# A change to a kernel

A Trainium2 kernel in Tile for eight cores. Each change is traced through the code before it is run; then its result is given, and at the end why.

## The inputs

From the reference program:

~~~python
kernel_name = 'mk_decoder_preln_d1_seqx_r4_a8357d'
~~~

The reference program's inputs, by name, type and shape, before any split over the cores:

~~~text
x: bfloat16 [32, 100, 256]
ctx_768: bfloat16 [32, 361, 192]
L0_attn_mu_x: bfloat16 [256]
L0_attn_W_x1: bfloat16 [160, 256]
L0_attn_W_x2: bfloat16 [256, 160]
L0_attn_x_bias: bfloat16 [5, 256]
L0_attn_W_r: bfloat16 [128, 256]
L0_attn_W_k: bfloat16 [128, 256]
L0_attn_W_v: bfloat16 [256, 256]
L0_attn_W_g: bfloat16 [256, 256]
L0_attn_A_w: bfloat16 [64, 256]
L0_attn_B_w: bfloat16 [128, 64]
L0_attn_b_w: bfloat16 [128]
L0_attn_bonus: bfloat16 [4, 32]
L0_attn_gn_weight: bfloat16 [256]
L0_attn_gn_bias: bfloat16 [256]
L0_attn_W_o: bfloat16 [256, 256]
L0_xattn_Wq: bfloat16 [256, 256]
L0_xattn_bq: bfloat16 [256]
L0_xattn_Wk: bfloat16 [192, 256]
L0_xattn_bk: bfloat16 [256]
L0_xattn_Wv: bfloat16 [192, 256]
L0_xattn_bv: bfloat16 [256]
L0_xattn_Wo: bfloat16 [256, 256]
L0_xattn_bo: bfloat16 [256]
L0_ffn_Wr: bfloat16 [8, 256]
L0_ffn_W1: bfloat16 [8, 1024, 256]
L0_ffn_W2: bfloat16 [8, 256, 512]
~~~

## The kernel

This version passes the check below. Parts that the changes do not touch are left out, as marked.

~~~python
import numpy as np
import ml_dtypes
import concourse.bass as bass
import concourse.tile as tile
from concourse import mybir
BF = mybir.dt.bfloat16
F32 = mybir.dt.float32
U16 = mybir.dt.uint16
ALU = mybir.AluOpType
ACT = mybir.ActivationFunctionType
AX = mybir.AxisListType
NB, T, D = 4, 100, 256
NT = NB * T
NKV = 361
KT = [(0, 128), (128, 128), (256, 105)]
LV = [128, 64, 32, 16, 8, 4]
def input_shard_spec():
    ax = ("core_a", "core_b", "hbm")
    return {"x": (ax, None, None), "ctx_768": (ax, None, None)}
def _decay_matrix():
    m = np.zeros((128, len(LV) * T), np.float32)
    for l, blk in enumerate(LV):
        c = blk // 2
        for t in range(T):
            mid = (t // blk) * blk + c
            if t >= mid:
                m[mid:t, l * T + t] = -1.0
            else:
                m[t + 1:min(mid, T), l * T + t] = -1.0
    return m.astype(ml_dtypes.bfloat16)
def _masks():
    s = (np.arange(128) % 32)[:, None]
    t = np.arange(32)[None, :]
    out = []
    for blk in (16, 8, 4):
        c = blk // 2
        out.append((s // blk == t // blk) & (s % blk < c) & (t % blk >= c))
    out.append((s // 2 == t // 2) & (s <= t))
    m = np.stack(out, 1)
    return m.reshape(128, 4 * 32)
# ... lines 41 to 70 left out
    return a.reshape([int(np.prod([size[t] for t in g])) for g in r])
class VT:
    n = 0
    def __init__(self, pool, shape, dt, name, tag, bufs, psum):
        self.pool, self.shape, self.dt, self.name, self.tag, self.bufs, self.psum = pool, list(shape), dt, name, tag, bufs, psum
        self.F = int(np.prod(shape[1:]))
        self.idx = np.arange(shape[0] * self.F, dtype=np.int32).reshape(shape)
        self.acc, self.real, self.ops, self.live = [], None, [], False
        VT.n += 1
        self.order = VT.n
    def __getitem__(self, k):
        return FA(self, [], self.idx, self.dt)[k]
    def get(self):
        if self.real is None:
            self.real = self.pool.tile(self.shape, self.dt, name=self.name, tag=self.tag, bufs=self.bufs)
        return self.real
class FA:
    def __init__(self, vt, chain, idx, dt):
        self.vt, self.chain, self.idx, self.dt = vt, chain, idx, dt
    @property
    def shape(self):
        return self.idx.shape
    def _mk(self, c, idx, dt=None):
        return FA(self.vt, self.chain + [c], idx, dt or self.dt)
    def __getitem__(self, k):
        return self._mk(lambda a: a[k], self.idx[k])
    def rearrange(self, p, **kw):
        return self._mk(lambda a: a.rearrange(p, **kw), _rearr(self.idx, p, kw))
    def unsqueeze(self, d):
        return self._mk(lambda a: a.unsqueeze(d), np.expand_dims(self.idx, d))
    def broadcast_to(self, s):
        return self._mk(lambda a: a.broadcast_to(s), np.broadcast_to(self.idx, s))
    def bitcast(self, dt):
        return self._mk(lambda a: a.bitcast(dt), self.idx, dt)
    def get(self):
        a = self.vt.get()
        for c in self.chain:
            a = c(a)
        return a
    def region(self):
        v, F = self.idx, self.vt.F
        p0, p1 = int(v.flat[0]) // F, int(v[-1].flat[0]) // F
        m = np.zeros(F, bool)
        m[v[0].ravel() % F] = True
        return p0, p1, int.from_bytes(np.packbits(m).tobytes(), "big")
    def free(self):
        return int(np.prod(self.idx.shape[1:]))
class Pool_:
    def __init__(self, pool, bufs, psum=False):
        self.pool, self.bufs, self.psum = pool, bufs, psum
    def tile(self, shape, dt, name=None, tag=None, bufs=None):
        return VT(self.pool, shape, dt, name, tag or name, bufs or self.bufs, self.psum)
class Op:
    pass
class Rec:
    def __init__(self, tc, handles):
        self.tc, self.ops, self.last, self.brk, self.bias, self.handles = tc, [], None, False, 0, handles
    def eng(self, key):
        return _Eng(self, key, self.handles[key])
    def copy(self, out, in_):
        n = out.free()
        def fn(use):
            if use == "S":
                self.handles["S"].copy(out=out.get(), in_=in_.get())
            else:
                self.handles["V"].tensor_copy(out=out.get(), in_=in_.get())
        self.add("V", fn, [in_], [out], 66.0 + n / 0.96, 70.0, alts={"V": 66.0 + n / 0.96, "S": 60.0 + n / 1.2})
    def collective(self, every, mine):
        def fn(use):
            ev, mg = every[:].get(), mine.get()
            with self.tc.collective(replica_groups=[list(range(8))], shared_outs=[ev], sems=1) as cc:
                (recv,) = cc.sems
                cc.remote_dma_broadcast_einops(ev, mg, remote_sem=recv, repeat="R p f -> S p R f")
                cc.wait_inc(recv, 16, acquire=[ev])
        self.add("G", fn, [mine], [every[:]], 1000.0, 4000.0)
    def add(self, key, fn, reads, writes, cost, lat, dma=False, tab=None, alts=None, peorder=False):
        o = None
        if key == "PE" and self.last is not None and self.last.key == "PE" and not self.brk:
# ... lines 149 to 155 left out
        o.fns.append(fn)
        o.cost += cost
        for isw, lst in ((False, reads), (True, writes)):
            for a in lst:
                p0, p1, m = a.region()
                t = a.vt
                for (po, pw, q0, q1, pm) in t.acc:
                    if po is not o and (isw or pw) and ((q0 <= p1 and p0 <= q1 and pm & m) or (t.psum and isw and pw and key == "PE")):
                        o.deps.add(po)
                t.acc.append((o, isw, p0, p1, m))
                if o not in t.ops:
                    t.ops.append(o)
                o.tiles.add(t)
        return o
    def split(self):
        self.brk = True
    def run(self, gap=60.0):
        ops = self.ops
# ... lines 174 to 177 left out
        for o in reversed(ops):
            o.lvl = o.cost + o.lat + max([s.lvl for s in succ[o]], default=0.0)
        nd = {o: len(o.deps) for o in ops}
        ready = {o: 0.0 for o in ops}
        avail = [o for o in ops if nd[o] == 0]
        free = {}
        tabs = None
        live = {}
        rem = {}
        for o in ops:
            for t in o.tiles:
                rem[t] = rem.get(t, 0) + 1
        pend = {}
        order = []
# ... lines 192 to 195 left out
        for k in pools:
            pools[k].sort(key=lambda t: t.order)
        slotfree = {k: [0.0] * v[0].bufs for k, v in pools.items()}
        while avail:
            best = None
            for o in avail:
                r = ready[o]
                newt = [t for t in o.tiles if not t.live]
                ok = True
                need = {}
                for t in newt:
                    k = self.slot_key(t)
                    need.setdefault(k, []).append(t)
                for k, ts in need.items():
                    f = sorted(slotfree[k])
                    old = next((t for t in pools[k] if not t.live), None)
                    res = 0 if old in ts else self.reserve(k)
                    if len(f) < len(ts) + res:
                        ok = False
                        break
                    r = max(r, f[len(ts) - 1])
                if not ok:
                    continue
                for key in ([o.key] if not o.alts else o.alts):
                    c = o.cost if not o.alts else o.alts[key]
                    s = max(r, free.get(key, 0.0))
                    if key == "S" and o.tab and o.tab != tabs:
                        s += 1300.0
                    sc = (s // gap, o.bias - o.lvl, s + c)
                    if best is None or sc < best[0]:
                        best = (sc, o, key, s, c, need)
            if best is None:
                raise RuntimeError("stuck: " + repr([(o.n, o.key) for o in avail[:10]]))
            _, o, key, s, c, need = best
            for k, ts in need.items():
                slotfree[k].sort()
                for t in ts:
                    slotfree[k].pop(0)
                    t.live = True
            if key == "S" and o.tab:
                tabs = o.tab
            free[key] = s + c
            o.use = key
            o.t0 = s
            end = s + c + o.lat
            avail.remove(o)
            order.append(o)
            for t in o.tiles:
                rem[t] -= 1
# ... lines 245 to 248 left out
            for q in succ[o]:
                same = (q.key == o.key == "PE")
                ready[q] = max(ready[q], s + c if same else end)
                nd[q] -= 1
                if nd[q] == 0:
                    avail.append(q)
        assert len(order) == len(ops), (len(order), len(ops))
        self.span = max(o.t0 for o in order)
        with self.tc.manual_schedule():
            for o in order:
                for f in o.fns:
                    f(o.use)
    def slot_key(self, t):
        return t.tag
    def reserve(self, k):
        return 4 if k == "p1" else 0
def _g(a):
    return a.get() if isinstance(a, FA) else a
class _Eng:
    def __init__(self, rec, key, handle):
        self.rec, self.key, self.h = rec, key, handle
    def __getattr__(self, name):
        def call(*args, **kw):
            return self.rec_op(name, args, kw)
        return call
    def rec_op(self, name, args, kw):
        pos = list(args)
        W, R = [], []
        allk = dict(kw)
        first = True
        for a in pos:
            if isinstance(a, FA):
                (W if first else R).append(a)
            first = False
        for k, a in allk.items():
            if isinstance(a, FA):
                (W if k == "out" else R).append(a)
        if name == "copy_predicated":
            R.append(allk["out"])
        key, h = self.key, self.h
        o = W[0] if W else None
        n = max([a.free() for a in W + R]) if W + R else 0
# ... lines 291 to 299 left out
        elif key == "PE":
# ... lines 301 to 305 left out
            if "tile_position" in kw:
                cost = max(7.0, n * 0.52 / 4)
            lat = 170.0
        elif key == "S":
            cost, lat = (60.0 if ps else 100.0) + n / 1.2, 90.0
            f = pos[2] if name == "activation" else None
            tab = "silu" if f == ACT.Silu else ("exp" if f in (ACT.Exp, ACT.Square) else None)
        elif key == "V":
            rate = 0.96
            if not ps and name in ("tensor_copy", "tensor_scalar", "memset"):
                rate *= 4 if b16 else 2
            elif not ps and name == "tensor_tensor" and b16:
                rate *= 2
            cost, lat = 66.0 + n / rate, 60.0
        else:
            if name == "memset":
                cost, lat = 40.0 + n * 0.84, 60.0
            else:
                cost, lat = 200.0 + n * 2.5, 60.0
        def fn(use):
            getattr(h, name)(*[_g(a) for a in pos], **{k: _g(a) for k, a in kw.items()})
        return self.rec.add(key, fn, R, W, cost, lat, dma=dma, tab=tab, alts=alts)
def kernel(tc, ins, outs):
    nc = tc.nc
    out = outs[0]
    rec = Rec(tc, {"V": nc.vector, "S": nc.scalar, "G": nc.gpsimd, "PE": nc.tensor, "SP": nc.sync})
    V, S, G, PE, SY = (rec.eng(k) for k in ("V", "S", "G", "PE", "SP"))
    cp = lambda out, in_: rec.copy(out, in_)
    NL = len(LV) * T
    eye = np.eye(128, dtype=np.float32)
    hm = np.zeros((128, 2), np.float32)
    hm[:, 0] = ((np.arange(128) // 16) % 2 == 0) * 0.25
    hm[:, 1] = ((np.arange(128) // 16) % 2 == 1) * 0.25
    CC = 128 + 128 + 2 + NL
    const_d = nc.inline_tensor(np.concatenate([eye, _masks().astype(np.float32), hm, _decay_matrix().astype(np.float32)], 1)
                               .astype(ml_dtypes.bfloat16), name="c_all")
    with tc.tile_pool(name="w", bufs=1) as wp_, tc.tile_pool(name="a", bufs=1) as aa_, \
            tc.tile_pool(name="r", bufs=2) as rp_, \
            tc.tile_pool(name="ps", bufs=8, space=bass.MemoryType.PSUM) as pp_:
        wp, ap_, rp, pp = Pool_(wp_, 1), Pool_(aa_, 1), Pool_(rp_, 2), Pool_(pp_, 8, True)
        def ps(dt=F32, name="pt"):
            return pp.tile([128, 512 if dt == F32 else 1024], dt, tag="p1", name=name)
        mul = lambda o, a, b: V.tensor_tensor(out=o, in0=a, in1=b, op=ALU.mult)
        mhalf = wp.tile([T, 8], F32, name="mhalf")
        V.memset(mhalf[:], -0.5)
        x_sb = wp.tile([T, NB, D], BF, name="x_sb")
        xv = ins["x"].rearrange("b t c -> t b c")
        cst = wp.tile([128, CC], BF, name="cst")
        vrow = wp.tile([32, 128], BF, name="vrow")
        V.memset(vrow[:], 0.0)
        wx2n = wp.tile([128, 2, 160], BF, name="wx2n")
        bwn = wp.tile([128, 64], BF, name="bwn")
        bwT = wp.tile([65, 128], BF, name="bwT")
        ctx_n = wp.tile([128, NB, 3, 192], BF, name="ctx_n")
        wk1 = wp.tile([128, D], BF, name="wk1")
        wk2 = wp.tile([65, D], BF, name="wk2")
        wv1 = wp.tile([128, D], BF, name="wv1")
        wv2 = wp.tile([65, D], BF, name="wv2")
        wq = wp.tile([128, 2, D], BF, name="wq")
        wo = wp.tile([128, 2, D], BF, name="wo")
        bo = wp.tile([T, D], BF, name="bo")
        wrn = wp.tile([8, D], BF, name="wrn")
        ident = cst[:, 0:128]
        maskb = cst[:, 128:256].rearrange("p (l t) -> p l t", l=4)
        maski = maskb.bitcast(U16)
        decay = cst[:, 258:258 + NL]
        r2 = lambda k: ins[k].rearrange("(k p) -> k p", p=128)
        row = lambda k: ins[k].rearrange("(o c) -> o c", o=1)
        def tload(name, rows, cols, src=None):
            t = wp.tile([128, cols // 128, rows], BF, name="T" + name)
            SY.dma_start_transpose(out=t[:], in_=ins[name][:, :] if src is None else src)
            return t
        if True:
            SY.dma_start(out=x_sb[:], in_=xv)
            wx1T = tload("L0_attn_W_x1", 160, 256)
            wx2T = tload("L0_attn_W_x2", 256, 128, src=ins["L0_attn_W_x2"][:, 0:128])
            awT = tload("L0_attn_A_w", 64, 256)
            wrT = tload("L0_attn_W_r", 128, 256)
# ... lines 384 to 388 left out
            SY.dma_start(out=wo[:], in_=ins["L0_xattn_Wo"].rearrange("(k p) c -> p k c", p=128))
            SY.dma_start(out=bo[:], in_=row("L0_xattn_bo").broadcast_to([T, D]))
            SY.dma_start(out=wrn[:], in_=ins["L0_ffn_Wr"][:, :])
            W1T, W2T = [], []
            for e in range(8):
                t1 = wp.tile([128, 2, 1024], BF, name="W1T%d" % e)
                SY.dma_start_transpose(out=t1[:], in_=ins["L0_ffn_W1"][e])
                W1T.append(t1)
                t2 = wp.tile([128, 4, 256], BF, name="W2T%d" % e)
                SY.dma_start_transpose(out=t2[:], in_=ins["L0_ffn_W2"][e])
                W2T.append(t2)
        S.dma_start(out=cst[:], in_=const_d[:, :])
        S.dma_start(out=wx2n[:], in_=ins["L0_attn_W_x2"].rearrange("(k p) c -> p k c", p=128))
        S.dma_start(out=bwn[:], in_=ins["L0_attn_B_w"][:, :])
        for i in range(2):
            S.dma_start(out=ctx_n[:, :, i, :], in_=ins["ctx_768"][:, i * 128:(i + 1) * 128, :].rearrange("b p c -> p b c"))
        xT = wp.tile([128, 2, NB, T + 1], BF, name="xT")
        V.memset(xT[:, :, :, 0:1], 0.0)
        KQ = wp.tile([128, 2, 2, 7, 2, 128], BF, name="KQ")
        ones = wp.tile([128, 32], BF, name="ones")
        V.memset(ones[:], 1.0)
        ctxT1 = wp.tile([128, NB, NKV], BF, name="ctxT1")
        ctxT2 = wp.tile([65, NB, NKV], BF, name="ctxT2")
        V.memset(ctxT2[64:65, :, :], 1.0)
        wt = wp.tile([65, NT], BF, name="wt")
        V.memset(wt[64:65, :], 1.0)
        mine = wp.tile([128, NB * D], BF, name="mine")
        def ln_stats(src, g):
            st = rp.tile([T, 2, 6], F32, name="st")
            mv = rp.tile([T, 2, 2], F32, name="mv")
            rs = rp.tile([T, 2], F32, name="rs")
            for j in range(2):
                V.bn_stats(out=st[:, j, :], in_=src[:, 2 * g + j, :])
                V.bn_aggr(out=mv[:, j, :], in_=st[:, j, :])
            V.tensor_scalar(out=rs[:], in0=mv[:, :, 1], scalar1=1e-5, scalar2=None, op0=ALU.add)
            G.tensor_tensor(out=rs[:], in0=rs[:], in1=mhalf[:, 0:2], op=ALU.pow)
            return mv, rs
        def ln_T(src, g, dst, off, mv, rs, tagn):
            xn = rp.tile([T, 2, D], BF, name="xn")
            for j in range(2):
                V.tensor_scalar(out=xn[:, j, :], in0=src[:, 2 * g + j, :], scalar1=mv[:, j, 0:1], scalar2=rs[:, j:j + 1],
                                op0=ALU.subtract, op1=ALU.mult)
            pt = ps(BF)
            for k in range(2):
                for j in range(2):
                    c = (2 * k + j) * T
                    PE.transpose(pt[:, c:c + T], xn[:, j, k * 128:(k + 1) * 128], ident[0:T, 0:T])
            cp(out=dst[:, :, 2 * g:2 * g + 2, off:off + T], in_=pt[:, 0:4 * T].rearrange("p (k b t) -> p k b t", k=2, b=2))
        st1 = []
        if True:
# ... lines 439 to 446 left out
            st1.append(ln_stats(x_sb, 1))
            G.dma_start(out=ctx_n[0:105, :, 2, :], in_=ins["ctx_768"][:, 256:361, :].rearrange("b p c -> p b c"))
            for w1_, w2_, n, bn in ((wk1, wk2, "L0_xattn_Wk", "L0_xattn_bk"), (wv1, wv2, "L0_xattn_Wv", "L0_xattn_bv")):
                G.dma_start(out=w1_[:], in_=ins[n][0:128, :])
                G.dma_start(out=w2_[0:64, :], in_=ins[n][128:192, :])
                G.dma_start(out=w2_[64:65, :], in_=row(bn))
            G.memset(KQ[:, 0], 0.0)
            G.memset(KQ[:, 1], 0.0)
            G.memset(mine[96:128, :], 0.0)
        ln_T(x_sb, 0, xT, 1, *st1[0], "1")
        vec = wp.tile([128, 32], F32, name="vec")
        hmask = wp.tile([128, 2], F32, name="hmask")
        gnh = wp.tile([128, 4], F32, name="gnh")
        wx2Tb = wp.tile([32, 256], BF, name="wx2Tb")
        wrt = wp.tile([128, 2, 8], BF, name="wrt")
        sel = wp.tile([8, 8, 128], BF, name="sel")
        pv = ps(BF)
        PE.transpose(pv[:, 0:32], vrow[:, :], ident[0:32, 0:32])
        cp(out=vec[:], in_=pv[:, 0:32])
        pw = ps(BF)
        for k in range(2):
            PE.transpose(pw[0:32, k * 128:(k + 1) * 128], wx2n[:, k, 128:160], ident)
        PE.transpose(pw[0:64, 256:384], bwn[:, :], ident)
        cp(out=wx2Tb[:], in_=pw[0:32, 0:256])
        cp(out=bwT[0:64, :], in_=pw[0:64, 256:384])
        V.tensor_copy(out=hmask[:], in_=cst[:, 256:258])
        V.tensor_scalar(out=gnh[:], in0=vec[:, 13:17], scalar1=0.5, scalar2=None, op0=ALU.mult)
        wmu = wp.tile([128, 2, 160], BF, name="wmu")
        wmm = wp.tile([128, 2, 160], BF, name="wmm")
        for k in range(2):
            V.tensor_scalar(out=wmu[:, k, :], in0=wx1T[:, k, :], scalar1=vec[:, k:k + 1], scalar2=None, op0=ALU.mult)
        V.tensor_tensor(out=wmm[:], in0=wx1T[:], in1=wmu[:], op=ALU.subtract)
        vs = wp.tile([128, 2, 4], F32, name="vs")
        wvc = wp.tile([128, 2, 256], BF, name="wvc")
        A = ap_.tile([T, 4, NB, T], BF, name="A")
        x1 = ap_.tile([T, NB, D], F32, name="x1")
        x1b = ap_.tile([T, NB, D], F32, name="x1b")
        h4 = lambda a: a.rearrange("p k (h v) -> p k h v", h=4)
        def phase1(g):
            KS, QS = KQ[:, g, 0], KQ[:, g, 1]
# ... lines 487 to 490 left out
            delta = rp.tile([128, 2, 200], BF, name="delta")
# ... lines 492 to 500 left out
            z0 = rp.tile([128, 200], BF, name="z0")
            z1 = rp.tile([32, 200], BF, name="z1")
# ... lines 503 to 505 left out
            def mixed(n):
# ... lines 507 to 513 left out
                t = rp.tile([128, 2, 200], BF, name="dm%d" % n)
# ... lines 515 to 518 left out
            def proj_T(outp, wT, n, c0, cn):
                i = 0
                for k in range(2):
                    for rhs in (x0(k), v3(dm[n][:, k, :])):
                        PE.matmul(outp, wT[:, k, c0:c0 + cn], rhs, start=(i == 0), stop=(i == 3))
                        i += 1
# ... lines 525 to 533 left out
            w_sb = rp.tile([T, 2, 128], BF, name="w_sb")
# ... lines 535 to 538 left out
            E = rp.tile([128, 6, 2, T], BF, name="E")
# ... lines 540 to 544 left out
            qk = rp.tile([128, 2, 2, T], BF, name="qk")
# ... lines 546 to 574 left out
            v_sb = rp.tile([T, 2, D], BF, name="v_sb")
            cp(out=v_sb[:].rearrange("p b c -> p (b c)"), in_=vp[0:T, :])
            mixed(4)
            gp = ps()
            for m in range(2):
                proj_T(gp[:, m * 200:m * 200 + 200], wgT, 4, m * 128, 128)
            sg = rp.tile([128, 400], BF, name="sg")
            th = rp.tile([128, 400], BF, name="th")
            S.activation(th[:], gp[:, 0:400], ACT.Tanh, scale=0.5)
            V.scalar_tensor_tensor(out=sg[:], in0=th[:], scalar=1.0, in1=gp[:, 0:400], op0=ALU.add, op1=ALU.mult)
            on = rp.tile([T, 2, D], BF, name="on")
            pts = [ps() for h in range(4)]
            hs = lambda h: slice(32 * h, 32 * h + 32)
            for j in range(2):
                for h in range(4):
                    PE.matmul(pts[h][0:T, j * T:(j + 1) * T], KS[hs(h), 0, j, 0:T], QS[hs(h), 0, j, 0:T],
                              start=(j == 0), stop=False, tile_position=(32 * h, 0), skip_group_check=True)
            for j in range(2):
                for r, c, w in ((0, 32, 32), (64, 96, 4)):
                    for h in range(4):
                        PE.matmul(pts[h][r:r + 32, j * T + c:j * T + c + w], KS[hs(h), 1, j, r:r + 32], QS[hs(h), 1, j, c:c + w],
                                  start=False, stop=False, tile_position=(32 * h, r), skip_group_check=True)
                for i in range(3):
                    for h in range(4):
                        PE.matmul(pts[h][32 * i:32 * i + 32, j * T + 32 * i:j * T + 32 * i + 32], KS[hs(h), 2, j, 32 * i:32 * i + 32],
                                  QS[hs(h), 2, j, 32 * i:32 * i + 32],
                                  start=False, stop=True, tile_position=(32 * h, 32 * i), skip_group_check=True)
                for lv in range(4):
                    for i in range(4):
                        for h in range(4):
                            c = 200 + lv * 64 + j * 32
                            PE.matmul(pts[h][32 * i:32 * i + 32, c:c + 32], KS[hs(h), 3 + lv, j, 32 * i:32 * i + 32],
                                      QS[hs(h), 3 + lv, j, 32 * i:32 * i + 32],
                                      start=False, stop=True, tile_position=(32 * h, 32 * i), skip_group_check=True)
            Dg = rp.tile([128, 4, 2, 32], BF, name="Dg")
            for h in range(4):
                cp(out=A[:, h, b0:b0 + 2, :], in_=pts[h][0:T, 0:2 * T].rearrange("p (b t) -> p b t", b=2))
                for lv in range(4):
                    src = pts[h][:, 200 + lv * 64:264 + lv * 64].rearrange("p (b t) -> p b t", b=2)
                    mk = (maskb if lv == 0 else maski)[:, lv, :].unsqueeze(1).broadcast_to([128, 2, 32])
                    if lv == 0:
                        V.tensor_tensor(out=Dg[:, h], in0=src, in1=mk, op=ALU.mult)
                    else:
                        V.copy_predicated(out=Dg[:, h], mask=mk, data=src)
            for i in range(4):
                n = 32 if i < 3 else 4
                av = A[32 * i:32 * i + n, :, b0:b0 + 2, 32 * i:32 * i + n]
                V.tensor_tensor(out=av, in0=av, in1=Dg[32 * i:32 * i + n, :, :, 0:n], op=ALU.add)
            op_ = ps()
            for j in range(2):
                for h in range(4):
                    PE.matmul(op_[0:T, j * 256 + 64 * h:j * 256 + 64 * h + 64], A[:, h, b0 + j, :], v_sb[:, j, 64 * h:64 * h + 64],
                              start=True, stop=True)
            sq = rp.tile([T, 512], F32, name="sq", bufs=1)
            S.activation(sq[:], op_[0:T, :], ACT.Square)
            var = rp.tile([T, 8], F32, name="var")
            V.tensor_reduce(out=var[:], in_=sq[:].rearrange("p (h v) -> p h v", v=64), axis=AX.X, op=ALU.add)
            V.tensor_scalar(out=var[:], in0=var[:], scalar1=1.0 / 64, scalar2=1e-5, op0=ALU.mult, op1=ALU.add)
            G.tensor_tensor(out=var[:], in0=var[:], in1=mhalf[:], op=ALU.pow)
            V.tensor_tensor(out=on[:].rearrange("p b (h v) -> p (b h) v", h=4), in0=op_[0:T, :].rearrange("p (h v) -> p h v", v=64),
                            in1=var[:].unsqueeze(2).broadcast_to([T, 8, 64]), op=ALU.mult)
            ot = ps(BF)
            for m in range(2):
# ... lines 638 to 640 left out
            ao = rp.tile([128, 2, 200], BF, name="ao")
            for m in range(2):
                V.tensor_scalar(out=ao[:, m, :], in0=ot[:, m * 200:m * 200 + 200], scalar1=gnh[:, m:m + 1], scalar2=gnh[:, 2 + m:3 + m],
                                op0=ALU.mult, op1=ALU.add)
                mul(ao[:, m, :], ao[:, m, :], sg[:, m * 200:m * 200 + 200])
            xp = ps()
            for j in range(2):
# ... lines 648 to 652 left out
        kT = ap_.tile([128, 2, NB, NKV], BF, name="kT")
        v2 = ap_.tile([128, NB, 3, D], BF, name="v2")
        def kvprep(b):
            ct = ps(BF)
            for i, (o, n) in enumerate(KT):
                PE.transpose(ct[:, o:o + n], ctx_n[0:n, b, i, 0:128], ident[0:n, 0:n])
                PE.transpose(ct[0:64, 384 + o:384 + o + n], ctx_n[0:n, b, i, 128:192], ident[0:n, 0:n])
            cp(out=ctxT1[:, b, :], in_=ct[:, 0:NKV])
            cp(out=ctxT2[0:64, b, :], in_=ct[0:64, 384:384 + NKV])
            for m in range(2):
                kp = ps()
                PE.matmul(kp[:, 0:NKV], wk1[:, m * 128:(m + 1) * 128], ctxT1[:, b, :], start=True, stop=False)
                PE.matmul(kp[:, 0:NKV], wk2[:, m * 128:(m + 1) * 128], ctxT2[:, b, :], start=False, stop=True)
                if m == 0:
                    cp(out=kT[:, m, b, :], in_=kp[:, 0:NKV])
                else:
                    cp(out=kT[:, m, b, :], in_=kp[:, 0:NKV])
            va, vb = ps(), ps()
            for i, (o, n) in enumerate(KT):
                vv = va[0:n, i * 256:i * 256 + 256] if i < 2 else vb[0:n, 0:256]
                PE.matmul(vv, ctxT1[:, b, o:o + n], wv1[:], start=True, stop=False)
                PE.matmul(vv, ctxT2[:, b, o:o + n], wv2[:], start=False, stop=True)
            cp(out=v2[:, b, 0:2, :].rearrange("p a c -> p (a c)"), in_=va[:, :])
            cp(out=v2[0:105, b, 2, :], in_=vb[0:105, 0:256])
        woj = wp.tile([128, 2, 2, D], BF, name="woj")
        def wo_prep():
            for m in range(2):
                for j in range(2):
                    V.tensor_scalar(out=woj[:, m, j, :], in0=wo[:, m, :], scalar1=hmask[:, j:j + 1], scalar2=4.0, op0=ALU.mult, op1=ALU.mult)
            pr = ps(BF)
            for k in range(2):
                PE.transpose(pr[:, 8 * k:8 * k + 8], wrn[:, k * 128:(k + 1) * 128], ident[0:8, 0:8])
            cp(out=wrt[:].rearrange("p a b -> p (a b)"), in_=pr[:, 0:16])
            V.tensor_copy(out=sel[:], in_=ident[0:8, 0:8].unsqueeze(2).broadcast_to([8, 8, 128]))
        x2T = ap_.tile([128, 2, NB, T], BF, name="x2T")
        x2 = ap_.tile([T, NB, D], F32, name="x2")
        def phase2(g):
            mv, rs = ln_stats(x1, g)
            ln_T(x1, g, x2T, 0, mv, rs, "2")
            Q2 = rp.tile([128, 2, 2, 200], BF, name="Q2")
            qp = ps()
            for m in range(2):
                for k in range(2):
                    PE.matmul(qp[:, m * 200:m * 200 + 200], wq[:, k, m * 128:(m + 1) * 128], x2T[:, k, 2 * g:2 * g + 2, :],
                              start=(k == 0), stop=(k == 1))
                for j in range(2):
                    V.tensor_scalar(out=Q2[:, m, j, :], in0=qp[:, m * 200:m * 200 + 200], scalar1=vec[:, 17 + m:18 + m],
                                    scalar2=hmask[:, j:j + 1], op0=ALU.add, op1=ALU.mult)
            steps = [(j, i) for j in range(2) for i in range(3)]
            Ps, avs = {}, {}
            def scores(j, i):
                b = 2 * g + j
                o, n = KT[i]
                P = rp.tile([128, 4, 2, 200], BF, name="P", bufs=3)
                Ps[j, i] = P
                scs = [ps() for _ in range(4)]
                for m in range(2):
                    for gi in range(4):
                        PE.matmul(scs[gi][0:n, m * 200:(m + 1) * 200], kT[32 * gi:32 * gi + 32, m, b, o:o + n],
                                  Q2[32 * gi:32 * gi + 32, m, :, j * T:(j + 1) * T], start=True, stop=True, tile_position=(32 * gi, 0))
                for gi in range(4):
                    S.activation(P[0:n, gi].rearrange("p m c -> p (m c)"), scs[gi][0:n, 0:400], ACT.Exp)
            def pv_(j, i):
                b = 2 * g + j
                o, n = KT[i]
                if i == 0:
                    avs[j] = (ps(), ps())
                av, sm = avs[j]
                P = Ps.pop((j, i))
                for m in range(2):
                    for dst, w in ((av, None), (sm, ones)):
                        for gi in range(4):
                            lhs = v2[0:n, b, i, 128 * m + 32 * gi:128 * m + 32 * gi + 32] if w is None else w[0:n, :]
                            PE.matmul(dst[32 * gi:32 * gi + 32, m * 200:(m + 1) * 200], lhs, P[0:n, gi, m, :],
                                      start=(i == 0 and m == 0), stop=(i == 2), tile_position=(0, 32 * gi), skip_group_check=True)
                if i == 2:
                    R = rp.tile([128, 400], F32, name="R", bufs=1)
                    V.reciprocal(out=R[:], in_=sm[:, 0:400])
                    TT = rp.tile([128, 2, 2, T], BF, name="TT")
                    mul(TT[:].rearrange("p m j t -> p (m j t)"), av[:, 0:400], R[:])
                    yp = ps()
                    n_ = 0
                    for m in range(2):
                        for jj in range(2):
                            PE.matmul(yp[0:T, 0:256], TT[:, m, jj, :], woj[:, m, jj, :], start=(n_ == 0), stop=(n_ == 3))
                            n_ += 1
                    V.tensor_tensor(out=x2[:, b, :], in0=yp[0:T, 0:256], in1=x1b[:, b, :], op=ALU.add)
            for n_, st_ in enumerate(steps):
                scores(*st_)
                if n_ > 0:
                    pv_(*steps[n_ - 1])
            pv_(*steps[-1])
        x3T = ap_.tile([128, 2, NB, T], BF, name="x3T")
        everys = [ap_.tile([128, 8, 2 * D], BF, name="every%d" % g) for g in range(2)]
        def phase3(g):
            mv, rs = ln_stats(x2, g)
            ln_T(x2, g, x3T, 0, mv, rs, "3")
            lp = ps()
            for j in range(2):
                for k in range(2):
                    PE.matmul(lp[0:T, j * 8:(j + 1) * 8], x3T[:, k, 2 * g + j, :], wrt[:, k, :], start=(k == 0), stop=(k == 1))
            lg = rp.tile([T, 2, 8], F32, name="lg")
            cp(out=lg[:].rearrange("p b e -> p (b e)"), in_=lp[0:T, 0:16])
            mx = rp.tile([T, 2, 8], F32, name="mx")
            for j in range(2):
                V.max(out=mx[:, j, :], in_=lg[:, j, :])
            ex = rp.tile([T, 2, 8], F32, name="ex")
            V.tensor_tensor(out=ex[:], in0=lg[:], in1=mx[:, :, 0:1].broadcast_to([T, 2, 8]), op=ALU.subtract)
            S.activation(ex[:], ex[:], ACT.Exp)
            ge = rp.tile([T, 2, 8], F32, name="ge")
            V.tensor_tensor(out=ge[:], in0=lg[:], in1=mx[:, :, 1:2].broadcast_to([T, 2, 8]), op=ALU.is_ge)
            V.tensor_tensor(out=ge[:], in0=ge[:], in1=ex[:], op=ALU.mult)
            dd = rp.tile([T, 2], F32, name="dd")
            V.tensor_reduce(out=dd[:], in_=ge[:], axis=AX.X, op=ALU.add)
            V.reciprocal(out=dd[:], in_=dd[:])
            gt = rp.tile([T, 2, 8], BF, name="gt")
            V.tensor_tensor(out=gt[:], in0=ge[:], in1=dd[:].unsqueeze(2).broadcast_to([T, 2, 8]), op=ALU.mult)
            gtp = ps(BF)
            for j in range(2):
                PE.transpose(gtp[0:8, j * T:(j + 1) * T], gt[:, j, :], ident[0:T, 0:T])
            gT = rp.tile([8, 200], BF, name="gT")
            cp(out=gT[:], in_=gtp[0:8, 0:200])
            GB = rp.tile([128, 8, 200], BF, name="GB", bufs=1)
            for e2 in range(4):
                gb = ps()
                for j in range(2):
                    PE.matmul(gb[:, j * 200:j * 200 + 200], sel[:, 2 * e2 + j, :], gT[:], start=True, stop=True)
                cp(out=GB[:, 2 * e2:2 * e2 + 2, :].rearrange("p e t -> p (e t)"), in_=gb[:, 0:400])
            x3 = lambda k: x3T[:, k, 2 * g:2 * g + 2, :].rearrange("p b t -> p (b t)")
            acc = ps(name="acc")
            for e in range(8):
                xg = rp.tile([128, 2, 200], BF, name="xg", bufs=3)
                (V if e < 2 else G).tensor_tensor(out=xg[:], in0=x3T[:, :, 2 * g:2 * g + 2, :].rearrange("p k b t -> p k (b t)"),
                                in1=GB[:, e, :].unsqueeze(1).broadcast_to([128, 2, 200]), op=ALU.mult)
                at = rp.tile([128, 4, 200], BF, name="at", bufs=2)
                for f2 in range(2):
                    hg, hv = ps(), ps()
                    for fi in range(2):
                        f = 2 * f2 + fi
                        for k in range(2):
                            PE.matmul(hg[:, fi * 200:fi * 200 + 200], W1T[e][:, k, 512 + f * 128:640 + f * 128], x3(k), start=(k == 0), stop=(k == 1))
                    for fi in range(2):
                        f = 2 * f2 + fi
                        for k in range(2):
                            PE.matmul(hv[:, fi * 200:fi * 200 + 200], W1T[e][:, k, f * 128:128 + f * 128], xg[:, k, :], start=(k == 0), stop=(k == 1))
                    si = rp.tile([128, 400], BF, name="si", bufs=3)
                    S.activation(si[:], hg[:, 0:400], ACT.Silu)
                    V.tensor_tensor(out=at[:, 2 * f2:2 * f2 + 2, :].rearrange("p f t -> p (f t)"), in0=hv[:, 0:400], in1=si[:], op=ALU.mult)
                for f in range(4):
                    for m in range(2):
                        PE.matmul(acc[:, m * 200:m * 200 + 200], W2T[e][:, f, m * 128:(m + 1) * 128], at[:, f, :],
                                  start=(e == 0 and f == 0 and m == 0), stop=(e == 7 and f == 3), skip_group_check=True)
            yT = rp.tile([128, 2, 200], BF, name="yT")
            cp(out=yT[:, 0, :], in_=acc[:, 0:200])
            cp(out=yT[:, 1, :], in_=acc[:, 200:400])
            yt = ps(BF)
            for j in range(2):
                for m in range(2):
                    PE.transpose(yt[0:T, j * 256 + m * 128:j * 256 + m * 128 + 128], yT[:, m, j * T:(j + 1) * T], ident)
            mg = mine[:, g * 512:(g + 1) * 512]
            V.tensor_tensor(out=mg[0:T, :], in0=yt[0:T, 0:512], in1=x2[:, 2 * g:2 * g + 2, :].rearrange("p b c -> p (b c)"), op=ALU.add)
            ev = everys[g]
            rec.collective(ev, mg)
            ov = out.rearrange("(r b) t c -> t r b c", r=8)
            for j in range(2):
                (SY if j == 0 else S).dma_start(out=ov[:, :, 2 * g + j, :], in_=ev[0:T, :, j * D:(j + 1) * D])
        phase1(0)
        kvprep(0)
        kvprep(1)
        wo_prep()
        ln_T(x_sb, 1, xT, 1, *st1[1], "1")
        phase1(1)
        kvprep(2)
        kvprep(3)
        phase2(0)
        phase2(1)
        phase3(0)
        phase3(1)
        rec.run()
~~~

## The check

Each version is built for the chip and then run in the instruction-level simulator with its race detector on. The run must end, and the outputs must be finite and agree with the reference within bounds. A version can fail by a data race, a semaphore race, a deadlock, NaN or inf, wrong values, a read of memory that it has not written, or a refusal by the build. The simulator fills memory that was never written with NaN and refuses most reads of bytes that still belong to an earlier tile. Tile gives a tile its slot at its first write; tiles of one tag take their slots in the order in which the code first writes them, while other ready work may be reordered; a deadlock over slots is found when the kernel is built.

## Change 1, to the kernel above

~~~diff
--- before.py
+++ after.py
@@ -182,7 +182,7 @@
         avail = [o for o in ops if nd[o] == 0]
         free = {}
         tabs = None
-        live = {}
+        cols = {}
         rem = {}
         for o in ops:
             for t in o.tiles:
@@ -219,6 +219,8 @@
                 for key in ([o.key] if not o.alts else o.alts):
                     c = o.cost if not o.alts else o.alts[key]
                     s = max(r, free.get(key, 0.0))
+                    if key == "PE" and cols.get(int(s // 3413) - 1, 0) < 3060:
+                        c = c * 1.62
                     if key == "S" and o.tab and o.tab != tabs:
                         s += 1300.0
                     sc = (s // gap, o.bias - o.lvl, s + c)
@@ -235,6 +237,8 @@
             if key == "S" and o.tab:
                 tabs = o.tab
             free[key] = s + c
+            if key == "PE":
+                cols[int(s // 3413)] = cols.get(int(s // 3413), 0) + o.cost / 0.52
             o.use = key
             o.t0 = s
             end = s + c + o.lat
@@ -254,7 +258,7 @@
                     avail.append(q)
         assert len(order) == len(ops), (len(order), len(ops))
         self.span = max(o.t0 for o in order)
-        with self.tc.manual_schedule():
+        with self.tc.nc.allow_low_precision(reason="bf16 operands of the next matmul"), self.tc.manual_schedule():
             for o in order:
                 for f in o.fns:
                     f(o.use)
@@ -336,8 +340,10 @@
     hm = np.zeros((128, 2), np.float32)
     hm[:, 0] = ((np.arange(128) // 16) % 2 == 0) * 0.25
     hm[:, 1] = ((np.arange(128) // 16) % 2 == 1) * 0.25
-    CC = 128 + 128 + 2 + NL
-    const_d = nc.inline_tensor(np.concatenate([eye, _masks().astype(np.float32), hm, _decay_matrix().astype(np.float32)], 1)
+    CC = 128 + 128 + 2 + NL + 16
+    one_d = nc.inline_tensor(np.ones((1, NB * NKV), np.float32).astype(ml_dtypes.bfloat16), name="c_one")
+    const_d = nc.inline_tensor(np.concatenate([eye, _masks().astype(np.float32), hm, _decay_matrix().astype(np.float32),
+                                           np.eye(4, dtype=np.float32).reshape(1, 16).repeat(128, 0)], 1)
                                .astype(ml_dtypes.bfloat16), name="c_all")
     with tc.tile_pool(name="w", bufs=1) as wp_, tc.tile_pool(name="a", bufs=1) as aa_, \
             tc.tile_pool(name="r", bufs=2) as rp_, \
@@ -405,13 +411,17 @@
         xT = wp.tile([128, 2, NB, T + 1], BF, name="xT")
         V.memset(xT[:, :, :, 0:1], 0.0)
         KQ = wp.tile([128, 2, 2, 7, 2, 128], BF, name="KQ")
-        ones = wp.tile([128, 32], BF, name="ones")
-        V.memset(ones[:], 1.0)
+        ind = wp.tile([128, 4, 32], BF, name="ind")
+        V.tensor_copy(out=ind[:].rearrange("p c (a b) -> p c a b", b=4), in_=cst[:, 858:874].rearrange("p (c b) -> p c b", b=4).unsqueeze(2).broadcast_to([128, 4, 8, 4]))
+        SB = wp.tile([128, 4, 128], BF, name="SB")
+        for c in range(4):
+            G.tensor_copy(out=SB[:, c].rearrange("p (g r) -> p g r", r=32),
+                          in_=cst[:, 0:128].rearrange("p (g r) -> p g r", r=32)[:, :, c:c + 1].broadcast_to([128, 4, 32]))
         ctxT1 = wp.tile([128, NB, NKV], BF, name="ctxT1")
         ctxT2 = wp.tile([65, NB, NKV], BF, name="ctxT2")
-        V.memset(ctxT2[64:65, :, :], 1.0)
+        S.dma_start(out=ctxT2[64:65, :, :].rearrange("p b k -> p (b k)"), in_=one_d[:, :])
         wt = wp.tile([65, NT], BF, name="wt")
-        V.memset(wt[64:65, :], 1.0)
+        S.dma_start(out=wt[64:65, :], in_=one_d[:, 0:NT])
         mine = wp.tile([128, NB * D], BF, name="mine")
         def ln_stats(src, g):
             st = rp.tile([T, 2, 6], F32, name="st")
@@ -450,8 +460,11 @@
                 G.dma_start(out=w1_[:], in_=ins[n][0:128, :])
                 G.dma_start(out=w2_[0:64, :], in_=ins[n][128:192, :])
                 G.dma_start(out=w2_[64:65, :], in_=row(bn))
-            G.memset(KQ[:, 0], 0.0)
-            G.memset(KQ[:, 1], 0.0)
+            for g in range(2):
+                G.memset(KQ[:, g, 0, 0, :, 64:T], 0.0)
+                G.memset(KQ[:, g, 1, 0, :, 0:64], 0.0)
+                G.memset(KQ[:, g, :, 2, :, 0:96], 0.0)
+                G.memset(KQ[:, g, 1, 3:7, :, T:128], 0.0)
             G.memset(mine[96:128, :], 0.0)
         ln_T(x_sb, 0, xT, 1, *st1[0], "1")
         vec = wp.tile([128, 32], F32, name="vec")
@@ -601,21 +614,22 @@
                                   start=False, stop=True, tile_position=(32 * h, 32 * i), skip_group_check=True)
                 for lv in range(4):
                     for i in range(4):
+                        w = 32 if i < 3 else 4
                         for h in range(4):
                             c = 200 + lv * 64 + j * 32
-                            PE.matmul(pts[h][32 * i:32 * i + 32, c:c + 32], KS[hs(h), 3 + lv, j, 32 * i:32 * i + 32],
+                            PE.matmul(pts[h][32 * i:32 * i + w, c:c + 32], KS[hs(h), 3 + lv, j, 32 * i:32 * i + w],
                                       QS[hs(h), 3 + lv, j, 32 * i:32 * i + 32],
                                       start=False, stop=True, tile_position=(32 * h, 32 * i), skip_group_check=True)
             Dg = rp.tile([128, 4, 2, 32], BF, name="Dg")
             for h in range(4):
-                cp(out=A[:, h, b0:b0 + 2, :], in_=pts[h][0:T, 0:2 * T].rearrange("p (b t) -> p b t", b=2))
+                cp(A[:, h, b0:b0 + 2, :], pts[h][0:T, 0:2 * T].rearrange("p (b t) -> p b t", b=2))
                 for lv in range(4):
-                    src = pts[h][:, 200 + lv * 64:264 + lv * 64].rearrange("p (b t) -> p b t", b=2)
-                    mk = (maskb if lv == 0 else maski)[:, lv, :].unsqueeze(1).broadcast_to([128, 2, 32])
+                    src = pts[h][0:T, 200 + lv * 64:264 + lv * 64].rearrange("p (b t) -> p b t", b=2)
+                    mk = (maskb if lv == 0 else maski)[0:T, lv, :].unsqueeze(1).broadcast_to([T, 2, 32])
                     if lv == 0:
-                        V.tensor_tensor(out=Dg[:, h], in0=src, in1=mk, op=ALU.mult)
+                        V.tensor_tensor(out=Dg[0:T, h], in0=src, in1=mk, op=ALU.mult)
                     else:
-                        V.copy_predicated(out=Dg[:, h], mask=mk, data=src)
+                        V.copy_predicated(out=Dg[0:T, h], mask=mk, data=src)
             for i in range(4):
                 n = 32 if i < 3 else 4
                 av = A[32 * i:32 * i + n, :, b0:b0 + 2, 32 * i:32 * i + n]
@@ -703,7 +717,7 @@
             def scores(j, i):
                 b = 2 * g + j
                 o, n = KT[i]
-                P = rp.tile([128, 4, 2, 200], BF, name="P", bufs=3)
+                P = rp.tile([128, 4, 2, 200], BF, name="P", bufs=4)
                 Ps[j, i] = P
                 scs = [ps() for _ in range(4)]
                 for m in range(2):
@@ -720,16 +734,22 @@
                 av, sm = avs[j]
                 P = Ps.pop((j, i))
                 for m in range(2):
-                    for dst, w in ((av, None), (sm, ones)):
-                        for gi in range(4):
-                            lhs = v2[0:n, b, i, 128 * m + 32 * gi:128 * m + 32 * gi + 32] if w is None else w[0:n, :]
-                            PE.matmul(dst[32 * gi:32 * gi + 32, m * 200:(m + 1) * 200], lhs, P[0:n, gi, m, :],
-                                      start=(i == 0 and m == 0), stop=(i == 2), tile_position=(0, 32 * gi), skip_group_check=True)
+                    for gi in range(4):
+                        PE.matmul(av[32 * gi:32 * gi + 32, m * 200:(m + 1) * 200], v2[0:n, b, i, 128 * m + 32 * gi:128 * m + 32 * gi + 32],
+                                  P[0:n, gi, m, :], start=(i == 0 and m == 0), stop=(i == 2), tile_position=(0, 32 * gi), skip_group_check=True)
+                for c in range(4):
+                    for gi in range(4):
+                        PE.matmul(sm[32 * gi:32 * gi + 32, 0:T], ind[0:n, c, :], P[0:n, gi, c // 2, (c % 2) * T:(c % 2) * T + T],
+                                  start=(i == 0 and c == 0), stop=(i == 2 and c == 3), tile_position=(0, 32 * gi), skip_group_check=True)
                 if i == 2:
-                    R = rp.tile([128, 400], F32, name="R", bufs=1)
-                    V.reciprocal(out=R[:], in_=sm[:, 0:400])
+                    R = rp.tile([128, T], BF, name="R")
+                    V.reciprocal(out=R[:], in_=sm[:, 0:T])
+                    for c in range(4):
+                        PE.matmul(sm[:, T + c * T:2 * T + c * T], SB[:, c, :], R[:], start=True, stop=True, skip_group_check=True)
+                    avs_ = rp.tile([128, 400], BF, name="avs")
+                    cp(avs_[:], av[:, 0:400])
                     TT = rp.tile([128, 2, 2, T], BF, name="TT")
-                    mul(TT[:].rearrange("p m j t -> p (m j t)"), av[:, 0:400], R[:])
+                    mul(TT[:].rearrange("p m j t -> p (m j t)"), sm[:, T:5 * T], avs_[:])
                     yp = ps()
                     n_ = 0
                     for m in range(2):
@@ -756,23 +776,21 @@
             mx = rp.tile([T, 2, 8], F32, name="mx")
             for j in range(2):
                 V.max(out=mx[:, j, :], in_=lg[:, j, :])
+            ms = rp.tile([T, 2], F32, name="ms")
+            V.tensor_tensor(out=ms[:], in0=mx[:, :, 0], in1=mx[:, :, 1], op=ALU.add)
             ex = rp.tile([T, 2, 8], F32, name="ex")
-            V.tensor_tensor(out=ex[:], in0=lg[:], in1=mx[:, :, 0:1].broadcast_to([T, 2, 8]), op=ALU.subtract)
-            S.activation(ex[:], ex[:], ACT.Exp)
+            V.scalar_tensor_tensor(out=ex[:], in0=ms[:].unsqueeze(2).broadcast_to([T, 2, 8]), scalar=-0.5, in1=lg[:], op0=ALU.mult, op1=ALU.add)
+            S.activation(ex[:], ex[:], ACT.Tanh)
             ge = rp.tile([T, 2, 8], F32, name="ge")
             V.tensor_tensor(out=ge[:], in0=lg[:], in1=mx[:, :, 1:2].broadcast_to([T, 2, 8]), op=ALU.is_ge)
-            V.tensor_tensor(out=ge[:], in0=ge[:], in1=ex[:], op=ALU.mult)
-            dd = rp.tile([T, 2], F32, name="dd")
-            V.tensor_reduce(out=dd[:], in_=ge[:], axis=AX.X, op=ALU.add)
-            V.reciprocal(out=dd[:], in_=dd[:])
             gt = rp.tile([T, 2, 8], BF, name="gt")
-            V.tensor_tensor(out=gt[:], in0=ge[:], in1=dd[:].unsqueeze(2).broadcast_to([T, 2, 8]), op=ALU.mult)
+            V.scalar_tensor_tensor(out=gt[:], in0=ex[:], scalar=1.0, in1=ge[:], op0=ALU.add, op1=ALU.mult)
             gtp = ps(BF)
             for j in range(2):
                 PE.transpose(gtp[0:8, j * T:(j + 1) * T], gt[:, j, :], ident[0:T, 0:T])
             gT = rp.tile([8, 200], BF, name="gT")
-            cp(out=gT[:], in_=gtp[0:8, 0:200])
-            GB = rp.tile([128, 8, 200], BF, name="GB", bufs=1)
+            V.tensor_scalar(out=gT[:], in0=gtp[0:8, 0:200], scalar1=0.5, scalar2=None, op0=ALU.mult)
+            GB = rp.tile([128, 8, 200], BF, name="GB", tag="P", bufs=4)
             for e2 in range(4):
                 gb = ps()
                 for j in range(2):
@@ -782,9 +800,9 @@
             acc = ps(name="acc")
             for e in range(8):
                 xg = rp.tile([128, 2, 200], BF, name="xg", bufs=3)
-                (V if e < 2 else G).tensor_tensor(out=xg[:], in0=x3T[:, :, 2 * g:2 * g + 2, :].rearrange("p k b t -> p k (b t)"),
+                (V if e % 4 == 0 else G).tensor_tensor(out=xg[:], in0=x3T[:, :, 2 * g:2 * g + 2, :].rearrange("p k b t -> p k (b t)"),
                                 in1=GB[:, e, :].unsqueeze(1).broadcast_to([128, 2, 200]), op=ALU.mult)
-                at = rp.tile([128, 4, 200], BF, name="at", bufs=2)
+                at = rp.tile([128, 4, 200], BF, name="at", tag="E")
                 for f2 in range(2):
                     hg, hv = ps(), ps()
                     for fi in range(2):
@@ -817,15 +835,21 @@
             for j in range(2):
                 (SY if j == 0 else S).dma_start(out=ov[:, :, 2 * g + j, :], in_=ev[0:T, :, j * D:(j + 1) * D])
         phase1(0)
+        rec.bias = 4000
         kvprep(0)
         kvprep(1)
         wo_prep()
+        rec.bias = 12000
         ln_T(x_sb, 1, xT, 1, *st1[1], "1")
         phase1(1)
         kvprep(2)
         kvprep(3)
+        rec.bias = 0
         phase2(0)
+        rec.bias = 12000
         phase2(1)
+        rec.bias = 0
         phase3(0)
+        rec.bias = 12000
         phase3(1)
         rec.run()
~~~

### Trace

1. The hunks, in the diff's order.
 - `run`: `live = {}` becomes `cols = {}`. A PE candidate costs 1.62 times more when the previous 3413 ns window was light, and `cols` is updated on issue.
 - Emission is wrapped in `allow_low_precision`.
 - Constants: `CC` grows by 16 and `one_d` [1, 1444] is new.
 - `ones` is replaced by `ind` [128,4,32] and `SB` [128,4,128]. Row 64 of `ctxT2` and `wt` now comes by DMA.
 - `KQ`: two full memsets become partial ones.
 - Phase 1: the last row block has `w = 4`; `Dg` and its sources stop at row T.
 - Phase 2: `P` has 4 slots; sums go to `sm[:, 0:T]`; `R` is bf16 [128,100]; `SB` matmuls write `sm[:, T:5T]`; tile `avs` is new.
 - Phase 3: gates come from Tanh; `GB` uses tag `P`; `at` uses tag `E`; `xg` is split differently.
 - `rec.bias` takes 4000, 12000 and 0.

2. Constants. Widths are 128+128+2+600 = 858, plus 16 = 874 = `CC`. `np.eye(4).reshape(1,16).repeat(128,0)` is [128,16], so the concatenation fits. `decay` still ends at 858, and `cst[:, 858:874]` is exactly the new block. `one_d` has 4·361 = 1444 elements, matching `ctxT2[64:65]` flattened, and `one_d[:, 0:NT]` has 400, matching `wt[64:65, :]`. Both rows get ones before the bias matmuls, because `add` links a reader of [0..64] to the writer of row 64 through `q0 <= p1 and p0 <= q1`.

3. `ind`: the target `"p c (a b) -> p c a b", b=4` is [128,4,8,4] and the source is unsqueezed at 2 to the same shape. Hence `ind[k,c,4a+b]` = 1 where b = c. `SB[:, c]` copies `ident[:, 32g+c]` over the 32 columns of group g, so `SB[p,c,32g+r]` = 1 only at p = 32g+c. GpSimd reads and writes SBUF only here.

4. Does the sum land in the right rows? For gi = 0, c = 0, i = 0, `start` clears the bits of quadrant 0 in the bank and writes sums to rows with r%4 = 0 and zeros elsewhere. c = 1..3 add their rows, and i = 1, 2 accumulate; the last is i = 2, c = 3. Each other gi starts its own quadrant. The PSUM page of the Trainium skill says the clear covers the bank for only the quadrants written, so one gi does not disturb another. Row 32gi+r ends with the sum for c = r%4. The `P` slice `c // 2, (c % 2)*T` is m = c//2 and local block c%2, the same column c·T of `av`.

5. Does the second use of `sm` damage the first? `R` reads `sm[:, 0:T]` first. The `SB` matmuls take `R[:]` as moving operand, so they depend on the reciprocal and PE cannot write the bank during that read. They write columns 100..199 up to 400..499, within 512. Each `start=True` clears bits, not data, so c = 0's columns survive c = 3. Output row 32g+r is R[32g+c], the reciprocal for c. `mul` reads `sm[:, T:5*T]` after all four, with `avs_` in SBUF, so it has only one PSUM input. The copy of `av` is in another bank.

6. Precision. `R` and `avs_` are bf16, each within about 0.4 percent before `TT`, which was bf16 already. `ones` sums stay in fp32. The low-precision context wraps emission, where `fn` actually runs.

7. `KQ` was wholly zeroed before; does a read now find unwritten bytes? Level 0 reads KS 0:100 and QS 0:100; zeros cover KS 64:100 and QS 0:64, leaving the natural halves of block 128 (c = 64) to the computation. Level 1 reads KS 0:32 and 64:96, QS 32:64 and 96:100, exactly the active halves of block 64. Level 2 reads 0:96 on both sides, all zeroed first. Levels 3 to 6 read KS 0:96 and, with `w = 4`, 96:100; QS 0:128 with T:128 zeroed. The remaining writes are in lines 546 to 574, left out, so whether they fill levels 3 to 6 over 0:T is not shown. The memset pattern matches a computation that does, and the narrowing of KS to 96:100 together with the QS tail is consistent with it.

8. Rows past 99 of `pts`. Block i = 3 now writes rows 96..99 only. Readers are `pts[h][0:T, ...]`, `maskb[0:T]` and `Dg[0:T]`; the last consumer is `Dg[96:100]`. No row from 100 on is read. The opening matmul with M = 100 clears all four quadrants, so columns from 200 are overwritten for j = 0 and j = 1, which use separate 32-column parts.

9. Gates. For the top two logits, `lg - (m1+m2)/2` is ±d/2. `(tanh+1)·ge` gives 2·sigmoid(±d), and `0.5` at `gT` makes it the two-way softmax that the removed lines formed. `mx[:, :, 0]` is [T,2], matching `ms`. The scalar operands are immediates. The Tanh was already used in phase 1.

10. Slots. `GB` is 1600 bf16 elements, the same 3200 bytes as `P`, and both give `bufs=4`. `at` is 1600 bytes in a 2400-byte `E` slot, both at 2. Can the sharing stick? `GB` of g = 0 is written after `phase2(0)` data is complete through `x2`, so it leaves three slots to `phase2(1)`. `GB` of g = 1 follows `phase2(1)`. `E` of phase 1 group 1 may wait for `at` tiles, whose release needs `acc`, `hg` and `hv`: at most 1 + 2 banks at a time, allowed beside `reserve` of 4. No cycle appears.

11. Does the new bias break tile order? `reserve("p1")` holds four banks for the oldest unwritten PSUM tile, and the largest new group visible in phase 1 is the four `pts`. A merged `pv_` and `scores` group may ask for more, but a later phase holding only `acc` frees its other banks on its own. Line 148 decides merging; lines 149 to 155, which carry it out, are left out. Tiles are created in `get()` at emission, so the emitted order is the first-write order.

12. Scheduler names: `live` is a dictionary with no visible use; the code uses `t.live`. Lines 192 to 195 and 245 to 248 are left out. `ones` has no visible remaining reader either. `c` scaled by 1.62 reaches `free`, `end`, `ready` and the score; dependencies are untouched.

13. Space: `R` falls from 1600 to 2·200 bytes, `avs` adds 1600, `P` adds 3200, the removed `GB` tag frees 3200 and the `at` tag 3200, while `SB` and `ind` add about 1.2 KiB. The net is not growth.

14. Weighing. No printed line gives a fault. The riskiest new access is the read of `KQ` without the full memset, closed for the zero halves by `KQ[:, g, :, 2, :, 0:96]` and its neighbours, and resting otherwise on left-out writers. Next is the reuse of `sm`, closed by `R[:]` being the matmul operand. A stuck slot order is the other remainder. The forecast is a pass.

Verdict before the run: it passes the check (chance of passing: 80 in 100).

### Result

The version passed the check.

## Why change 1 passed

A near version read memory that it had not written, or went out of bounds:

~~~text
concourse.bass_interp.WorkerFailure: Worker process crashed during simulation: 1 (exit code 1), 2 (exit code 1), 3 (exit code 1), 4 (exit code 1), 5 (exit code 1), 6 (exit code 1), 7 (exit code 1), 8 (exit code 1)
Worker 1 raised RuntimeError: Attempt to read data for psum tensor pt_607 (id: 56) accessed memory that's potentially conflicting with
- pt_561 (line 85, id: 49)
(The other workers' errors are in this exception's `raised`, and on stderr.)
~~~

From that version to this one:

~~~diff
--- before.py
+++ after.py
@@ -465,4 +465,5 @@
                 G.memset(KQ[:, g, 1, 0, :, 0:64], 0.0)
                 G.memset(KQ[:, g, :, 2, :, 0:96], 0.0)
+                G.memset(KQ[:, g, 1, 3:7, :, T:128], 0.0)
             G.memset(mine[96:128, :], 0.0)
         ln_T(x_sb, 0, xT, 1, *st1[0], "1")
@@ -617,6 +618,6 @@
                         for h in range(4):
                             c = 200 + lv * 64 + j * 32
-                            PE.matmul(pts[h][32 * i:32 * i + w, c:c + w], KS[hs(h), 3 + lv, j, 32 * i:32 * i + w],
-                                      QS[hs(h), 3 + lv, j, 32 * i:32 * i + w],
+                            PE.matmul(pts[h][32 * i:32 * i + w, c:c + 32], KS[hs(h), 3 + lv, j, 32 * i:32 * i + w],
+                                      QS[hs(h), 3 + lv, j, 32 * i:32 * i + 32],
                                       start=False, stop=True, tile_position=(32 * h, 32 * i), skip_group_check=True)
             Dg = rp.tile([128, 4, 2, 32], BF, name="Dg")
~~~

The easiest place to break is the last row block of the level products in `phase1`. With `w = 4` for `i = 3`, the matmul writes only `pts[h][96:100]`, but the evacuation still reads whole 32-column blocks: `pts[h][0:T, 200 + lv * 64:264 + lv * 64]`. The output slice `c:c + 32` keeps all 32 columns of rows 96 to 99 written. Its moving operand `QS[..., 32 * i:32 * i + 32]` then reaches columns 100 to 127, which `G.memset(KQ[:, g, 1, 3:7, :, T:128], 0.0)` fills now that the full `KQ` memsets are gone.

The near version wrote `c:c + w`, four columns, for that block. In rows 96 to 99, columns 4 to 31 of each 32-column piece were left unwritten by the new tile, while `src` read them. Its run stopped because a read of PSUM tensor `pt_607` touched memory "potentially conflicting with" `pt_561`, an earlier PSUM tile. The message does not print the reading instruction; likely it is the `tensor_tensor` or `copy_predicated` on `src`. The rule comes from the checker: most reads of bytes that still belong to an earlier tile are refused. The mask keeps some of those columns (at `lv` 0 it is one for columns 8 to 15); the later `Dg[..., 0:n]` would discard all of them, but that does not prevent the read.

On a chip. No chip run of this version is shown, and a pass in the simulator leaves that open.

The trace in hindsight. The forecast was right. Steps 7 and 8 decide it, though step 8 tests only rows: "No row from 100 on is read" is true, but the columns of rows 96 to 99 are closed only by `c:c + 32`, which it never ties to the read of all 64 columns per level. Step 14 ranks `KQ` and `sm` first and omits this.

Step 13 holds: "the `at` tag 3200" is 2·4·200·2 = 3200 bytes, and "The net is not growth" is true as well. In bytes per partition before any padding, `R` 1600 to 400, `avs` +1600, `P` +3200, `GB` -3200, `at` -3200, `SB` +1024, `ind` 256 for `ones` 64, `ms` +16, `dd` -16, `cst` +32 give -1552, so the net claim stands.

Steps 7, 11 and 12 rested partly on left-out lines; the pass settles the `KQ` and slot doubts.

To carry over. When a matmul into a shared PSUM tile is narrowed, compare its written rows and columns with every later read of that tile, masked reads included, and check who now fills the operand bytes that a removed memset covered.
